# A change to a kernel

A Trainium2 kernel in Tile. Each change is traced through the code before it is run; then its result is given, and at the end why.

## The inputs

From the reference program:

~~~python
kernel_name = 'mk_adj_resnorm_d2_adj_256_572df4'
def setup_inputs(seed: int = 0):
    np.random.seed(seed)
    _w = jnp.asarray
    def _rec_inputs():
        import jax
        import jax.numpy as jnp
        _gk = jax.random.key(seed)
        x = -0.0002928 + 1 * jax.random.normal(jax.random.fold_in(_gk, 1), (16, 1024, 256), jnp.float32)
        _a = jax.random.bernoulli(jax.random.fold_in(_gk, 2), 0.015625, (1024, 1024))
        _a = jnp.logical_or(_a, jnp.swapaxes(_a, -1, -2))
        _a = jnp.logical_or(_a, jnp.eye(1024, dtype=bool))
        _af = _a.astype(jnp.float32)
        _af = _af * jax.random.uniform(jax.random.fold_in(_gk, 3), (1024, 1024), jnp.float32, 0.05, 5.06092)
        adj = _af
        return x, adj
    x, adj = _rec_inputs()
    def _L0_gnn_setup():
        import jax, jax.numpy as jnp
        import numpy as np
        HEADS = 4
        key = jax.random.key(seed)
        k1, k2, k3 = jax.random.split(key, 3)
        B, N, C = (16, 1024, 256)
        x = jax.random.normal(k1, (B, N, C), dtype=jnp.float32)
        para = jnp.ones((1, C, 32, 32), dtype=jnp.float32)
        adj = jax.random.normal(k2, (N, N), dtype=jnp.float32)
        kv_w = jax.random.normal(k3, (C, 2 * C), dtype=jnp.float32) * 0.02
        return {'x': x, 'para': para, 'adj': adj, 'kv_w': kv_w}
    _L0_gnn_all = _L0_gnn_setup()
    _L0_gnn_in = {k: v for k, v in _L0_gnn_all.items() if k in ('para', 'kv_w', )}
    del _L0_gnn_all
    def _L1_gnn_setup():
        import jax, jax.numpy as jnp
        import numpy as np
        N = 6890
        B = 32
        IN_DIM = 256
        HID_DIM = 128
        def _make_adj(key):
            a = jax.random.uniform(key, (N, N), dtype=jnp.float32)
            a = (a < 0.001).astype(jnp.float32)
            a = jnp.maximum(a, a.T)
            deg = jnp.sum(a, axis=1, keepdims=True)
            return a / jnp.maximum(deg, 1.0)
        def _graph_conv(x, adj, w_loop, w_neigh, b):
            loop = jnp.einsum('bnd,dh->bnh', x, w_loop)
            neigh = jnp.einsum('nm,bmh->bnh', adj, jnp.einsum('bnd,dh->bnh', x, w_neigh))
            return loop + neigh + b
        key = jax.random.key(seed)
        k = jax.random.split(key, 8)
        s1 = 1.0 / np.sqrt(IN_DIM)
        s2 = 1.0 / np.sqrt(HID_DIM)
        return {'x': jax.random.normal(k[0], (B, N, IN_DIM), dtype=jnp.float32), 'adj': _make_adj(k[1]), 'w1_loop': jax.random.normal(k[2], (IN_DIM, HID_DIM), dtype=jnp.float32) * s1, 'w1_neigh': jax.random.normal(k[3], (IN_DIM, HID_DIM), dtype=jnp.float32) * s1, 'b1': jnp.zeros((HID_DIM,), dtype=jnp.float32), 'w2_loop': jax.random.normal(k[4], (HID_DIM, IN_DIM), dtype=jnp.float32) * s2, 'w2_neigh': jax.random.normal(k[5], (HID_DIM, IN_DIM), dtype=jnp.float32) * s2, 'b2': jnp.zeros((IN_DIM,), dtype=jnp.float32)}
    _L1_gnn_all = _L1_gnn_setup()
    _L1_gnn_in = {k: v for k, v in _L1_gnn_all.items() if k in ('w1_loop', 'w1_neigh', 'b1', 'w2_loop', 'w2_neigh', 'b2', )}
    del _L1_gnn_all
    return {
        "x": x,
        "adj": adj,
        "L0_gnn_para": _L0_gnn_in["para"],
        "L0_gnn_kv_w": _L0_gnn_in["kv_w"],
        "L1_gnn_w1_loop": _L1_gnn_in["w1_loop"],
        "L1_gnn_w1_neigh": _L1_gnn_in["w1_neigh"],
        "L1_gnn_b1": _L1_gnn_in["b1"],
        "L1_gnn_w2_loop": _L1_gnn_in["w2_loop"],
        "L1_gnn_w2_neigh": _L1_gnn_in["w2_neigh"],
        "L1_gnn_b2": _L1_gnn_in["b2"],
    }
~~~

## The kernel

This version passes the check below. Parts that the changes do not touch are left out, as marked.

~~~python
import math
from contextlib import ExitStack
import concourse.bass as bass
import concourse.tile as tile
from concourse import mybir
from concourse.bass import ts
from concourse.masks import make_identity
from concourse._compat import with_exitstack
F32 = mybir.dt.float32
I32 = mybir.dt.int32
AF = mybir.ActivationFunctionType
ALU = mybir.AluOpType
# ... lines 13 to 28 left out
):
    nc = tc.nc
    B, N, C = x.shape
    P = 128
    NT = N // P
    NC = C // P
    HEADS = 4
    HD = C // HEADS
    HID = w1_loop.shape[1]
    FB = 512
    NJ = N // FB
# ... lines 40 to 45 left out
    ROWS = 31
    S = 32
    NB = N // S
    LIFT = 32.0
    UNITS = [(pair, j) for pair in range(NC) for j in range(NJ)]
    Q = P // S
    const = ctx.enter_context(tc.tile_pool(name="const", bufs=1))
    xpool = ctx.enter_context(tc.tile_pool(name="xpool", bufs=3))
    work = ctx.enter_context(tc.tile_pool(name="work", bufs=1))
    small = ctx.enter_context(tc.tile_pool(name="small", bufs=4))
    psum = ctx.enter_context(tc.tile_pool(name="psum", bufs=2, space=bass.MemoryType.PSUM))
    dram = ctx.enter_context(tc.tile_pool(name="dram", bufs=2, space=bass.MemoryType.DRAM))
    def big_psum(name):
        return psum.tile([P, N], F32, tag="big", name=name, bufs=3)
    def half_psum(name):
        return big_psum(name)[:, 0:FB]
    def bank_psum(name):
        return psum.tile([P, FB], F32, tag="bank", name=name, bufs=2)
    def load_x(b, name):
        xb = xpool.tile([P, NT, C], F32, tag="x", name=f"x_{name}")
        nc.sync.dma_start(out=xb, in_=x[b].rearrange("(t p) c -> p t c", p=P))
        return xb
    def row_tile(name):
        return work.tile([P, N], F32, tag="row", name=name, bufs=ROWS)
    def load_blocked(b, name):
        tiles = []
        for cc in range(NC):
            t = row_tile(f"xB_{name}_{cc}")
            for a in range(Q):
                c0 = cc * P + a * S
                nc.sync.dma_start(
                    out=t[a * S:(a + 1) * S, :].rearrange("k (bn r) -> k bn r", r=S),
                    in_=x[b, :, c0:c0 + S].rearrange("(bn k) r -> k bn r", k=S))
            tiles.append(t)
        return tiles
    x_first = xpool.tile([P, NT, C], F32, tag="x", name="x_0")
    kvw_sb = const.tile([P, NC, 2 * C], F32, name="kvw_sb")
# ... lines 83 to 85 left out
    for eng, cols in (nc.scalar, slice(0, C)), (nc.sync, slice(C, 2 * C)):
        eng.dma_start(out=kvw_sb[:, :, cols], in_=kv_w[:, cols].rearrange("(cc p) f -> p cc f", p=P))
    w1l_sb = const.tile([P, NC, HID], F32, name="w1l_sb")
    w1n_sb = const.tile([P, NC, HID], F32, name="w1n_sb")
    w2l_sb = const.tile([HID, C], F32, name="w2l_sb")
    w2n_sb = const.tile([HID, C], F32, name="w2n_sb")
    b1_sb = const.tile([HID, 1], F32, name="b1_sb")
    b2_sb = const.tile([P, C], F32, name="b2_sb")
    kv_sums = dram.tile([P, N], F32, tag="kv_sums", name="kv_sums", bufs=1)
    def sum_kv_weights():
        t = row_tile("kv_sums")
# ... lines 97 to 104 left out
    def load_weights():
# ... lines 106 to 110 left out
        nc.sync.dma_start(out=b2_sb, in_=b2.rearrange("(o f) -> o f", o=1).to_broadcast([P, C]))
# ... lines 112 to 115 left out
    ident = const.tile([P, P], F32, name="ident")
    make_identity(nc, ident)
    neg_half = const.tile([P, NB], F32, name="neg_half")
    nc.gpsimd.memset(neg_half, -0.5)
    ones_sb = const.tile([P, 1], F32, name="ones_sb")
    nc.gpsimd.memset(ones_sb, 1.0)
    fold = const.tile([P, Q, S], F32, name="fold")
# ... lines 123 to 128 stand in the diff
    far_adj = {n: dram.tile([2, P, N], F32, tag=f"adj_{n}", name=f"adjT_{n}", bufs=1)
               for n in (*QUARTERS.values(), 1, 2, 3, 4)}
    def fetch(n, name):
        rows = []
        for h in range(2):
            rows.append(row_tile(f"adj_{n}_{name}_{h}"))
            nc.sync.dma_start(out=rows[h], in_=far_adj[n][h])
        return rows
# ... lines 137 to 141 left out
    def fetch_quarters(name, ready=None):
        return {ij: (ready or {}).get(n) or fetch(n, name) for ij, n in QUARTERS.items()}
    def adj_block(i, j, k, quarters):
        return of_rows(quarters[i, j], k)
    def adj_sums(quarters, k):
        w11, w12, w21, w22 = (of_rows(quarters[ij], k) for ij in QUARTERS)
        t13, t24 = (row_tile(f"adjT_{n}_{k}") for n in (13, 24))
        t = {1: t13[:, 0:FB], 3: t13[:, FB:N], 2: t24[:, 0:FB], 4: t24[:, FB:N]}
# ... lines 150 to 155 left out
    def adj_blocked(mt):
        t = row_tile(f"adjB_{mt}")
        for a in range(Q):
            nc.sync.dma_start(
                out=t[a * S:(a + 1) * S, :].rearrange("k (bn r) -> k bn r", r=S),
                in_=adj[:, mt * P + a * S:mt * P + (a + 1) * S].rearrange("(bn k) r -> k bn r", k=S))
        return t
    def channel_major(blocked, name):
        dst = work.tile([P, NC, N], F32, tag="xT", name=name, bufs=2)
        for cc in range(NC):
            nc.vector.transpose(dst[:, cc, :], blocked[cc])
# ... lines 167 to 173 stand in the diff
                for cc in range(NC):
                    nc.tensor.transpose(pts[j][cc][:, ts(t - j * TJ, P)], xb[:, t, ts(cc, P)], ident)
            for cc in range(NC):
                (nc.vector.tensor_copy if cc else nc.scalar.copy)(xT[:, cc, ts(j, FB)], pts[j][cc])
# ... lines 178 to 184 stand in the diff
        for t in range(NT):
            nc.tensor.transpose(pc[:, ts(t, P)], c_col[:, t:t + 1].to_broadcast([P, P]), ident)
        c_row = work.tile([P, N], F32, tag="c_row", name="c_row_0")
        nc.scalar.copy(c_row, pc)
        return c_row
    def fold_sums(part, name, psum_tile=bank_psum):
        pm = psum_tile(f"{name}_ps")
        nc.tensor.matmul(pm[:, 0:NB], fold.rearrange("p a k -> p (a k)"), part[:, 0, :], start=True, stop=True)
# ... lines 193 to 210 stand in the diff
            nc.vector.bn_stats(st, xb[:, t, :])
            nc.vector.bn_aggr(mv[:, t, :], st)
    def reciprocal_deviation(mv, name, eps, count=NT):
        rstd = small.tile([P, NT], F32, tag="rstd", name=f"rstd_{name}", bufs=2)[:, 0:count]
        nc.vector.tensor_scalar_add(rstd, mv[:, :, 1], eps)
        nc.gpsimd.tensor_tensor(rstd, rstd, neg_half[:, 0:count], ALU.pow)
        return rstd
    def normalize(mv, rstd, xb, count=NT):
        for t in range(count):
            nc.vector.tensor_scalar(xb[:, t, :], xb[:, t, :], mv[:, t, 0:1], rstd[:, t:t + 1],
                                    op0=ALU.subtract, op1=ALU.mult)
    def layernorm(xb, name):
        mv = small.tile([P, NT, 2], F32, tag="mv", name=f"mv_{name}", bufs=2)
        statistics(mv, xb, range(NT), name)
        normalize(mv, reciprocal_deviation(mv, name, EPS), xb)
    def by_node(t):
        return t.rearrange("p (bn r) -> p bn r", r=S)
    class BlockedNorm:
        def __init__(self, xB, sums, name):
            self.xB, self.sums, self.name = xB, sums, name
        def mean(self):
            mean = small.tile([P, NB], F32, tag="mean", name=f"mean1_{self.name}", bufs=2)
            nc.vector.tensor_scalar_mul(mean, fold_sums(self.sums, f"sum1_{self.name}"), 1.0 / C)
            for cc in range(NC):
                x_cc = by_node(self.xB[cc])
                nc.vector.tensor_sub(x_cc, x_cc, mean.unsqueeze(2).to_broadcast([P, NB, S]))
        def squares(self):
            self.sq = [row_tile(f"sq_{self.name}_{cc}") for cc in range(NC)]
            for cc in range(NC):
                nc.scalar.activation(self.sq[cc], self.xB[cc], AF.Square)
        def sum_squares(self):
            self.part = small.tile([P, NC, NB], F32, tag="part", name=f"sq_part_{self.name}", bufs=2)
            for cc in range(NC):
                nc.vector.tensor_reduce(self.part[:, cc, :], by_node(self.sq[cc]), AX.X, ALU.add)
            join(self.part)
        def variance(self):
            self.rstd = small.tile([P, NB], F32, tag="rstd1", name=f"rstd1_{self.name}", bufs=2)
            nc.vector.tensor_scalar(self.rstd, fold_sums(self.part, f"sum2_{self.name}", half_psum), 1.0 / C, EPS,
                                    op0=ALU.mult, op1=ALU.add)
            nc.gpsimd.tensor_tensor(self.rstd, self.rstd, neg_half, ALU.pow)
        def scale(self):
            for cc in range(NC):
                x_cc = by_node(self.xB[cc])
                nc.vector.tensor_mul(x_cc, x_cc, self.rstd.unsqueeze(2).to_broadcast([P, NB, S]))
        def spread(self):
            self.x1T = channel_major(self.xB, f"x1T_{self.name}")
            self.nodes = nodes = dram.tile([N, C], F32, tag="x1d", name=f"x1d_{self.name}", bufs=3)
            for cc in range(NC):
                for a in range(Q):
                    c0 = cc * P + a * S
                    nc.sync.dma_start(out=nodes[:, c0:c0 + S].rearrange("(bn k) r -> k bn r", k=S),
                                      in_=by_node(self.xB[cc][a * S:(a + 1) * S, :]))
    def keys(b, xT, between=lambda: None):
        kT = work.tile([P, NC, N], F32, tag="kT", name=f"kT_{b}")
        for kb in range(NC):
            pk = big_psum(f"k_ps_{b}_{kb}")
            for j in range(NJ):
# ... lines 268 to 274 left out
    def value_group(b, v, xT, g, copy):
        per = FB // C
        pv = bank_psum(f"v_ps_{b}_{g}")
        for i in range(per):
            for cc in range(NC):
                nc.tensor.matmul(pv[:, ts(i, C)], xT[:, cc, ts(g * per + i, P)], kvw_sb[:, cc, C:2 * C],
                                 start=(cc == 0), stop=(cc == NC - 1))
        copy(v[:, g * per:(g + 1) * per, :], pv.rearrange("p (i c) -> p i c", c=C))
    def values(b, xT, copy=nc.scalar.copy, groups=NT * C // FB):
        v = work.tile([P, NT, C], F32, tag="v", name=f"v_{b}")
# ... lines 285 to 287 left out
    class KeysValues:
        def __init__(self, b, xT):
            self.b, self.xT = b, xT
        def sums(self):
            w11, w12, w21, w22 = (self.xT[:, cc, ts(j, FB)] for cc in range(NC) for j in range(NJ))
            t13, t24 = (row_tile(f"K_{self.b}_{k}") for k in range(2))
            t1, t3, t2, t4 = t13[:, 0:FB], t13[:, FB:N], t24[:, 0:FB], t24[:, FB:N]
# ... lines 295 to 299 left out
        def load(self):
            t = row_tile(f"kv_sums_{self.b}")
            nc.sync.dma_start(out=t, in_=kv_sums)
            self.a = []
            for k in range(2):
                a11, a21, a12, a22 = (kvw_sb[:, cc, ts(2 * k + kb, P)] for cc in range(NC) for kb in range(NC))
                s1, s2, s3, s4 = (t[:, ts(4 * k + n, P)] for n in range(4))
                self.a.append({1: a11, 2: a12, 3: s4, 4: a22, 5: s1, 6: s2, 7: s3})
        def key(self, n, dst, again=False):
            nc.tensor.matmul(dst, self.a[0][n], self.w[n], start=not again, stop=True, skip_group_check=again)
        def value(self, n, dst, again=False):
            for t in range(TJ):
                nc.tensor.matmul(dst[:, ts(t, P)], self.w[n][:, ts(t, P)], self.a[1][n],
                                 start=not again and t == 0, stop=True, skip_group_check=again or t > 0)
        def run(self, between=lambda: None, later=lambda: None):
            b = self.b
            kT = work.tile([P, NC, N], F32, tag="kT", name=f"kT_{b}")
            v = work.tile([P, NT, C], F32, tag="v", name=f"v_{b}")
            def copies(name):
                s12, s34 = (row_tile(f"{name}snap_{b}_{k}") for k in range(2))
                return s12[:, 0:FB], s12[:, FB:N], s34[:, 0:FB], s34[:, FB:N]
# ... lines 321 to 326 left out
            copy, add = nc.scalar.copy, nc.vector.tensor_add
# ... lines 328 to 334 left out
            add(kT[:, 0, 0:FB], p1, k_next)
            self.value(2, v_next)
            add(block(0, 0), tiles(y1), tiles(v_next))
# ... lines 338 to 352 left out
            add(kT[:, 1, FB:N], u3, p7)
            add(block(1, 1), tiles(z3), tiles(y7))
            self.key(3, k_first, again=True)
            copy(kT[:, 0, FB:N], k_first)
# ... lines 357 to 359 left out
            add(kT[:, 1, 0:FB], u1, k_next)
            self.value(4, v_next, again=True)
            add(block(1, 0), tiles(z1), tiles(v_next))
            return kT, v
    class Queries:
        def __init__(self, b, xb):
            self.b, self.xb = b, xb
            self.wg, self.adj = {}, {}
            self.pg = None
        def load(self, t):
            self.adj[t] = row_tile(f"adj_{self.b}_{t}")
            nc.sync.dma_start(out=self.adj[t], in_=adj[t * P:(t + 1) * P, :])
        def load_para(self):
            self.para = []
            for cb in range(NC):
                self.para.append(row_tile(f"para_{self.b}_{cb}"))
                nc.sync.dma_start(out=self.para[cb],
                                  in_=para[:, cb * P:(cb + 1) * P].rearrange("o p a b -> (o p) (a b)"))
        def weigh(self, t):
            self.likeness(t)
            self.times_adj(t)
# ... lines 381 to 387 stand in the diff
            nc.vector.scalar_tensor_tensor(wg, wg, 1.0, self.adj.pop(t), op0=ALU.add, op1=ALU.mult)
        def step(self, t):
            if t == 0:
                self.pg = [big_psum(f"g_ps_{self.b}_{cb}") for cb in range(NC)]
            wg = self.wg.pop(t)
            for cb in range(NC):
                for j in range(NJ):
                    nc.tensor.matmul(self.pg[cb][:, ts(j, FB)], self.xb[:, t, ts(cb, P)], wg[:, ts(j, FB)],
                                     start=(t == 0), stop=(t == NT - 1))
        def end(self):
            qT = work.tile([P, NC, N], F32, tag="qT", name=f"qT_{self.b}")
            for cb in range(NC):
                nc.vector.tensor_mul(qT[:, cb, :], self.pg[cb], self.para[cb])
                nc.scalar.activation(qT[:, cb, :], qT[:, cb, :], AF.Relu, scale=QSCALE)
            return qT
    class FastQueries(Queries):
        def __init__(self, b, xb):
            super().__init__(b, xb)
            self.T = {}
        def block(self, i, j):
            return self.xb[:, j * TJ:(j + 1) * TJ, ts(i, P)]
        def left(self, eng):
            s12, s34 = (row_tile(f"S_{self.b}_{k}").rearrange("p (s t c) -> p s t c", s=2, c=P) for k in range(2))
# ... lines 411 to 414 left out
            self.S = [s12[:, 0], s12[:, 1], s34[:, 0], s34[:, 1]]
        def right(self, k):
            lo, hi = self.wg[k], self.wg[TJ + k]
            h0, h1 = ts(0, FB), ts(1, FB)
            t12 = row_tile(f"T_{self.b}_{k}")
            if k % 2 == 0:
                self.t4 = row_tile(f"T4_{self.b}_{k}")
# ... lines 422 to 427 left out
        def pair(self, k):
# ... lines 429 to 431 left out
        def step(self, k, halfway=None, at=7):
# ... lines 433 to 437 left out
            lo, hi = self.wg.pop(k), self.wg.pop(TJ + k)
            t12, t4 = self.T.pop(k)
            h0, h1 = ts(0, FB), ts(1, FB)
            terms = {1: (self.block(0, 0), lo[:, h0]), 2: (self.block(0, 1), hi[:, h0]), 3: (self.S[3], hi[:, h1]),
                     4: (self.block(1, 1), t4), 5: (self.S[0], t12[:, h0]), 6: (self.S[1], t12[:, h1]),
                     7: (self.S[2], lo[:, h1])}
# ... lines 444 to 448 left out
        def end(self, between, aside):
            qT = work.tile([P, NC, N], F32, tag="qT", name=f"qT_{self.b}")
            u = row_tile(f"U_{self.b}")
            h0, h1 = ts(0, FB), ts(1, FB)
            p = self.p
            add = nc.vector.tensor_add
            p1 = row_tile(f"P1_{self.b}")[:, h0]
            nc.scalar.copy(p1, p[1])
            aside()
            add(u[:, h0], p1, p[6])
            add(qT[:, 0, h0], p1, p[2])
            add(u[:, h1], u[:, h0], p[7])
            add(qT[:, 1, h0], u[:, h1], p[4])
            between()
            add(qT[:, 1, h1], u[:, h1], p[5])
            add(u[:, h0], u[:, h0], p[5])
            add(qT[:, 0, h1], u[:, h0], p[3])
            self.qT = qT
            return qT
        def scale(self):
            for cb in range(NC):
                nc.vector.tensor_mul(self.qT[:, cb, :], self.qT[:, cb, :], self.para[cb])
                nc.scalar.activation(self.qT[:, cb, :], self.qT[:, cb, :], AF.Relu, scale=QSCALE)
    class Attention:
        def __init__(self, b, xB, qT, kT, v):
            self.b, self.xB, self.qT, self.kT, self.v = b, xB, qT, kT, v
# ... lines 475 to 481 stand in the diff
                name = f"s_{b}_{u}_{mt}"
                split = first is not None and (first + mt) % 4 == 2
                if split:
                    halves = [bank_psum(f"{name}_{s}") for s in range(2)]
                else:
                    ps = big_psum(name)
                    halves = [ps[:, ts(s, FB)] for s in range(2)]
                for s in range(2):
                    rows = slice(s * HD, (s + 1) * HD)
                    nc.tensor.matmul(halves[s], self.kT[rows, pair, ts(mt, P)], self.qT[rows, pair, ts(j, FB)],
                                     start=True, stop=True)
                pr = row_tile(f"pr_{b}_{u}_{mt}")
                if split:
                    for s in range(2):
                        nc.scalar.activation(pr[:, ts(s, FB)], halves[s], AF.Exp)
# ... lines 497 to 516 stand in the diff
            prs = self.pr.pop(u)
            for mt in range(NT):
                for s in range(2):
                    nc.tensor.matmul(pav[s * HD:(s + 1) * HD, :],
                                     self.v[:, mt, pair * P + s * HD:pair * P + (s + 1) * HD],
                                     prs[mt][:, ts(s, FB)], start=(mt == 0), stop=(mt == NT - 1))
            self.o[u] = pav
            if turned:
                self.turn(u)
        def turn(self, u):
            name, pav = f"o_{self.b}_{u}", self.o[u]
            self.o[u] = work.tile([P, FB], F32, tag="o", name=name) if u % 2 else row_tile(name)[:, 0:FB]
            nc.vector.transpose(self.o[u], pav)
        def add(self, *units):
            b, half = self.b, FB // S
            u0, n = units[0], len(units)
            pd = bank_psum(f"den_ps_{b}_{u0}")
            den = pd[:, 0:2 * half * n]
            part = [self.parts.pop(u) for u in units][0]
            nc.tensor.matmul(den, fold.rearrange("p a k -> p (a k)"),
                             part[:, u0 % 2:u0 % 2 + n, :].rearrange("p u k -> p (u k)"), start=True, stop=True)
            den = den.rearrange("p (u s h) -> p u s h", u=n, s=2)
            rden = self.rden[:, u0 * half:(u0 + n) * half].rearrange("p (u h) -> p u h", u=n)
            for s in range(2):
                rows = slice(s * HD, (s + 1) * HD)
                nc.vector.reciprocal(rden[rows], den[rows, :, s, :])
            for k, u in enumerate(units):
                pair, j = UNITS[u]
                o = by_node(self.o.pop(u))
                nc.vector.tensor_mul(o, o, rden[:, k, :].unsqueeze(2).to_broadcast([P, half, S]))
                dst = by_node(self.xB[pair][:, ts(j, FB)])
                nc.vector.tensor_add(dst, dst, o)
                nc.vector.tensor_reduce(self.sums[:, pair, ts(j, half)], dst, AX.X, ALU.add)
            if u == len(UNITS) - 1:
                join(self.sums)
        def watch(self):
# ... lines 553 to 555 left out
    def safe_attention(b, xb, qT, kT, v):
        for pair in range(NC):
            for j in range(NJ):
                pav = bank_psum(f"zav_{b}_{pair}_{j}")
                den = small.tile([P, TJ, 2], F32, tag="den", name=f"zden_{b}_{pair}_{j}", bufs=2)
                for s in range(2):
                    rows = slice(s * HD, (s + 1) * HD)
                    probs = []
                    for i in range(TJ):
                        t = j * TJ + i
                        ps = big_psum(f"zs_{b}_{pair}_{t}_{s}")
                        for mj in range(NJ):
                            nc.tensor.matmul(ps[:, ts(mj, FB)], qT[rows, pair, ts(t, P)],
                                             kT[rows, pair, ts(mj, FB)], start=True, stop=True)
                        nmax = small.tile([P, 1], F32, tag="nmax", name=f"znmax_{b}_{pair}_{t}_{s}")
                        nc.vector.tensor_reduce(nmax, ps, AX.X, ALU.max, negate=True)
                        pr = row_tile(f"zpr_{b}_{pair}_{t}_{s}")
                        nc.scalar.activation(pr, ps, AF.Exp, bias=nmax, accum_out=den[:, i, s:s + 1])
                        probs.append(pr)
                    for mt in range(NT):
                        pt = big_psum(f"zpT_ps_{b}_{pair}_{j}_{s}_{mt}")
                        for i in range(TJ):
                            nc.tensor.transpose(pt[:, ts(i, P)], probs[i][:, ts(mt, P)], ident)
                        pT = work.tile([P, FB], F32, tag="row", name=f"zpT_{b}_{pair}_{j}_{s}_{mt}", bufs=ROWS)
                        nc.vector.tensor_copy(pT, pt[:, 0:FB])
                        nc.tensor.matmul(pav[rows, :], v[:, mt, pair * P + s * HD:pair * P + (s + 1) * HD], pT,
                                         start=(mt == 0), stop=(mt == NT - 1))
                oT = row_tile(f"zoT_{b}_{pair}_{j}")[:, 0:FB]
                nc.scalar.copy(oT, pav)
                rden = small.tile([P, TJ, 2], F32, tag="zrden", name=f"zrden_{b}_{pair}_{j}", bufs=2)
                nc.vector.reciprocal(rden, den)
                po = bank_psum(f"zo_ps_{b}_{pair}_{j}")
                for i in range(TJ):
                    nc.tensor.transpose(po[:, ts(i, P)], oT[:, ts(i, P)], ident)
                for i in range(TJ):
                    t = j * TJ + i
                    for s in range(2):
                        cols = slice(pair * P + s * HD, pair * P + (s + 1) * HD)
                        nc.vector.scalar_tensor_tensor(
                            xb[:, t, cols], po[:, i * P + s * HD:i * P + (s + 1) * HD], rden[:, i, s:s + 1],
                            xb[:, t, cols], op0=ALU.mult, op1=ALU.add)
    def blocked_of(xb, name):
        tiles = []
        for cc in range(NC):
            t = row_tile(f"x1B_{name}_{cc}")
            dst = t.rearrange("p (t i r) -> p t i r", i=Q, r=S)
            for i in range(Q):
                for a in range(Q):
                    c0 = cc * P + a * S
                    nc.sync.dma_start(out=dst[a * S:(a + 1) * S, :, i, :], in_=xb[i * S:(i + 1) * S, :, c0:c0 + S])
            tiles.append(t)
        return tiles
    class GraphConv:
        def __init__(self, b, xT, nodes=None, x=None):
            self.b, self.xT, self.nodes, self.x = b, xT, nodes, x
        def load_x(self):
            self.x = xpool.tile([P, NT, C], F32, tag="x", name=f"x1_{self.b}")
            nc.sync.dma_start(out=self.x, in_=self.nodes.rearrange("(t p) c -> p t c", p=P))
        def inner(self):
# ... lines 615 to 620 left out
            self.t1 = row_tile(f"t1_{b}").rearrange("p (t f) -> p t f", f=HID)
# ... lines 622 to 626 left out
        def relu(self, j, src):
            if j == 0:
                self.h1T = row_tile(f"h1T_{self.b}")
            nc.scalar.activation(self.h1T[:, ts(j, FB)], src, AF.Relu, bias=b1_sb, scale=1.0 / LIFT)
        def first(self, quarters, between=None):
            for j in range(NJ):
                ph = half_psum(f"h1_ps_{self.b}_{j}")
                self.loop(ph, j, start=True)
                for mt in range(NT):
                    if (j, mt) == (0, TJ) and between:
                        between()
                    nc.tensor.matmul(ph, self.t1[:, mt, :], adj_block(mt // TJ, j, mt % TJ, quarters),
                                     start=False, stop=(mt == NT - 1))
                self.relu(j, ph)
        def turn_blocks(self):
            h1B = row_tile(f"h1B_{self.b}")
            nc.vector.transpose(h1B, self.h1T)
            self.h1d = dram.tile([N, HID], F32, tag="h1d", name=f"h1d_{self.b}", bufs=2)
# ... lines 645 to 651 left out
        def turn(self, j):
            if j == 0:
                self.h1 = row_tile(f"h1_{self.b}")
            pt = half_psum(f"h1n_ps_{self.b}_{j}")
            for i in range(TJ):
                nc.tensor.transpose(pt[:, ts(i, P)], self.h1T[:, ts(j * TJ + i, P)], ident)
            nc.scalar.copy(self.h1[:, ts(j, FB)], pt)
# ... lines 659 to 697 left out
        def finish_aside(self, dst):
            shift = small.tile([P, NT], F32, tag="shift", name=f"shift_{self.b}", bufs=1)
            nc.vector.scalar_tensor_tensor(shift, self.mv[:, :, 0], -1.0, self.rstd, op0=ALU.mult, op1=ALU.mult)
            for t in range(NT):
                nc.scalar.activation(self.x[:, t, :], self.x[:, t, :], AF.Identity, bias=shift[:, t:t + 1],
                                     scale=self.rstd[:, t:t + 1])
            nc.sync.dma_start(out=dst.rearrange("(t p) c -> p t c", p=P), in_=self.x)
        def ending(self, dst, quarters, aside):
            per = FB // C
            parts, banks = [], {}
            def leave(g, mv, rstd, aside=True):
                rows = self.x[:, g * per:(g + 1) * per, :]
                if aside:
# ... lines 711 to 713 left out
                    for i in range(per):
                        nc.scalar.activation(rows[:, i, :], rows[:, i, :], AF.Identity, bias=shift[:, i:i + 1],
                                             scale=rstd[:, i:i + 1])
# ... lines 717 to 742 left out
    class Joined:
        def __init__(self, c1, c2):
            self.c1, self.c2, self.b = c1, c2, c1.b
            self.far = {}
        def fetch(self, *names):
            for n in names:
                self.far[n] = fetch(n, self.b)
        def left(self, eng):
            t1 = [self.c1.t1[:, j * TJ:(j + 1) * TJ, :] for j in range(2)]
            h1 = [self.c2.h1[:, ts(j, FB)].rearrange("p (t f) -> p t f", f=HID) for j in range(2)]
            s12, s34 = (row_tile(f"R_{self.b}_{k}").rearrange("p (s t f) -> p s t f", s=2, f=HID) for k in range(2))
# ... lines 754 to 758 left out
        def product(self, n, dst, start=False, again=False):
            rows = self.far[{1: "00", 2: "10", 3: "11", 4: 4, 5: 1, 6: 2, 7: 3}[n]]
            for k in range(TJ):
                nc.tensor.matmul(dst, self.x[n][:, k, :], of_rows(rows, k),
                                 start=(start and k == 0), stop=(k == TJ - 1), skip_group_check=again)
        def run(self, between=None):
            c1, c2, b = self.c1, self.c2, self.b
            between = between or {}
            def turn_to(n):
                for f in between.get(n, ()):
                    f()
            first, third, second = (half_psum(f"hu_ps_{b}_{i}") for i in range(3))
            s12, s34 = (row_tile(f"snap_{b}_{k}") for k in range(2))
            p1, u1, u3, p7 = s12[:, 0:FB], s12[:, FB:N], s34[:, 0:FB], s34[:, FB:N]
            c1.loop(third, 0, start=True)
            self.product(1, first, start=True)
            nc.scalar.copy(p1, first)
            turn_to(1)
            self.product(2, third)
            nc.vector.tensor_add(p1, p1, third)
            turn_to(2)
            self.product(6, first, again=True)
            nc.scalar.copy(u1, first)
            c1.relu(0, p1)
            turn_to(6)
            self.product(7, second, start=True)
            nc.scalar.copy(p7, second)
            turn_to(7)
            self.product(5, first, again=True)
            nc.scalar.copy(u3, first)
            turn_to(5)
            self.product(4, second, again=True)
            c2.uT = row_tile(f"uT_{c2.b}")
            nc.vector.tensor_add(c2.uT[:, 0:FB], u1, second)
            nc.gpsimd.tensor_add(c2.uT[:, FB:N], u3, p7)
            turn_to(4)
            c1.loop(first, 1, again=True)
            self.product(3, first, again=True)
            c1.relu(1, first)
            turn_to(3)
    def run():
        idle = bank_psum("idle")
        for _ in range(16):
            nc.tensor.transpose(idle[:, 0:P], ident, ident)
        xT, c_col = prepare_first(x_first)
# ... lines 804 to 809 left out
        tiles = {mt: adj_blocked(mt) for mt in (0, TJ, 1)}
        load_weights()
        def first_weights():
            q.c_row, q.c_col = first_row(c_col), c_col
# ... lines 814 to 820 left out
        xb = load_x(1, "1")
        quarters = {ij: [] for ij in QUARTERS}
        def turn_adj(mts):
            for mt in mts:
                i, k = mt // TJ, mt % TJ
                src = tiles.pop(mt)
                for j in range(NJ):
                    if k % 2 == 0:
                        quarters[i, j].append(row_tile(f"adjT_{i}{j}_{k // 2}"))
# ... lines 830 to 844 left out
        for b in range(B):
            more = b + 1 < B
            att = Attention(b, xB, qT, kT, v)
            c1, c2, c3 = (convs.get(b - k) for k in (1, 2, 3))
            both = Joined(c1, c2) if c2 else None
            if c1 and more:
                xb, blocked = coming
            if c2:
                c2.load_h1()
            if more:
                q = (FastQueries if c1 else Queries)(b + 1, xb)
            def load_next():
                nonlocal coming
                if b + 2 < B:
                    coming = load_x(b + 2, str(b + 2)), load_blocked(b + 2, str(b + 2))
# ... lines 860 to 863 left out
            def two_units(pair, before_first=lambda: None, before_second=lambda: None):
                u = NJ * pair
                att.outputs(u, half_psum, turned=False)
                before_first()
                att.turn(u)
                att.outputs(u + 1, turned=False)
                before_second()
                att.turn(u + 1)
            if more and not c1:
                for u in range(len(UNITS)):
                    att.scores(u)
                    if u:
                        att.add(u - 1)
                    att.outputs(u)
                    if u == 2:
                        for t in range(3):
# ... lines 880 to 891 stand in the diff
                att.add(0)
                att.outputs(1)
                for t in (0, TJ):
                    q.load(t)
                c1.inner()
                q.left(nc.gpsimd)
# ... lines 898 to 901 left out
                c1.first(quarters, lambda: (att.add(1), adj_sums(quarters, 1), adj_sums(quarters, 2), weigh_first()))
                c1.turn_blocks()
                att.scores(2)
                att.outputs(2)
# ... lines 906 to 909 left out
                att.scores(3)
                for t in (2, TJ + 2, 3, TJ + 3):
                    q.load(t)
                for t in (2, TJ + 2, 3, TJ + 3):
                    q.likeness(t)
                q.right(1)
# ... lines 916 to 934 stand in the diff
                          2: (lambda: att.add(0, 1),),
                          6: (lambda: q.likeness(0), lambda: c3 and c3.moments()),
                          7: (lambda: q.likeness(TJ),),
                          5: (weigh_first,),
                          4: (lambda: c3 and c3.finish(out[b - 3]),)})
                c2.last()
                c1.turn_blocks()
                att.both_scores(1)
# ... lines 943 to 946 left out
                    q.likeness(t)
                def weigh_second():
                    q.times_adj(1)
                    q.times_adj(TJ + 1)
                    q.right(1)
                two_units(1, before_second=weigh_second)
# ... lines 953 to 961 stand in the diff
                for t in range(3, NT):
                    q.load(t)
                for t in range(3, NT):
                    q.likeness(t)
                tiles[2] = adj_blocked(2)
                q.times_adj(3)
# ... lines 968 to 970 left out
                att.add(3)
                att.watch()
                for mt in (3, 5, 6, 7):
                    tiles[mt] = adj_blocked(mt)
# ... lines 975 to 978 left out
                norm.mean()
# ... lines 980 to 982 left out
                norm.squares()
                norm.sum_squares()
# ... lines 985 to 988 left out
                norm.variance()
# ... lines 990 to 993 left out
                kT, v = kv.run(later=lambda: (norm.scale(), norm.spread(), turn_adj((2, 3))))
                turn_adj((5, 6, 7))
            elif more:
                q.pair(2)
                q.step(0)
                q.step(1, lambda: att.add(*((2, 3) if both else (3,))), 5)
                q.pair(3)
                q.step(2, norm.mean)
# ... lines 1002 to 1004 left out
                qT = q.end(norm.sum_squares, norm.squares)
                xB = load_blocked(b + 1, f"a{b + 1}")
                load_next()
                kT, v = kv.run(norm.variance, q.scale)
                att.watch()
                if not c2:
                    adj_sums(quarters, 3)
                norm.scale()
                norm.spread()
            else:
                c2.load_x()
                both.fetch("00", "10", 2, 3)
# ... lines 1017 to 1024 stand in the diff
            convs[b] = GraphConv(b, norm.x1T, norm.nodes)
        c1, c2, c3, c4 = (convs[B - k] for k in (1, 2, 3, 4))
        both = Joined(c1, c2)
        both.fetch("00", "10", 2, 3, 1, 4, "11")
        quarters = fetch_quarters("e", both.far)
        c2.load_x()
        c1.inner()
        both.left(nc.vector)
# ... lines 1033 to 1035 left out
        both.run({2: (c3.moments,), 7: (lambda: c3.finish(out[B - 3]),), 4: (lambda: c1.turn(0),)})
        c2.last()
        c1.turn(1)
        c2.moments()
        c1.ending(out[B - 1], quarters, lambda: c2.finish_aside(out[B - 2]))
    with tc.manual_schedule():
        run()
    good = small.tile([P, 2], F32, tag="good", name="good", bufs=1)
    ext = small.tile([P, 2], F32, tag="ext", name="ext", bufs=1)
# ... lines 1045 to 1049 left out
    pn = bank_psum("good_ps")
    nc.tensor.matmul(pn[0:1, 0:1], good[:, 0:1], ones_sb, start=True, stop=True)
    n_good = small.tile([1, 1], I32, tag="n_good", name="n_good", bufs=1)
    nc.vector.tensor_copy(n_good, pn[0:1, 0:1])
    count = nc.values_load(n_good[0:1, 0:1])
    with tc.If(count < P):
        with tc.For_i(0, B, 1) as b:
# ... lines 1057 to 1063 stand in the diff
                q.weigh(t)
                q.step(t)
            q.load_para()
            safe_attention("z", xb, q.end(), kT, v)
            layernorm(xb, "za")
            conv = GraphConv("z", channel_major(blocked_of(xb, "z"), "x1T_z"), x=xb)
            quarters = fetch_quarters("z")
            conv.inner()
            conv.first(quarters)
            for j in range(NJ):
                conv.turn(j)
# ... lines 1075 to 1081 left out
def kernel(**inputs):
# ... lines 1083 to 1089 left out
    for name in _INS:
        a = _np.ascontiguousarray(inputs[name])
        arrays[f"in_{name}_dram"] = a
        args.append(nc.dram_tensor(f"in_{name}_dram", a.shape, _mybir.dt.from_np(a.dtype), kind="ExternalInput").ap())
    for i, (shape, dtype) in enumerate(_OUTS):
        dt = _mybir.dt.from_np(_np.dtype(dtype))
        args.append(nc.dram_tensor(f"out_{i}_dram", shape, dt, kind="ExternalOutput").ap())
# ... lines 1097 to 1101 left out
~~~

## The check

Each version is built for the chip and then run in the instruction-level simulator with its race detector on. The run must end, and the outputs must be finite and agree with the reference within bounds. A version can fail by a data race, a semaphore race, a deadlock, NaN or inf, wrong values, a read of memory that it has not written, or a refusal by the build. The simulator fills memory that was never written with NaN and refuses most reads of bytes that still belong to an earlier tile. Tile gives a tile its slot at its first write; tiles of one tag take their slots in the order in which the code first writes them, while other ready work may be reordered; a deadlock over slots is found when the kernel is built.

## Change 1, to the kernel above

~~~diff
--- before.py
+++ after.py
@@ -123,6 +123,10 @@
     nc.vector.tensor_reduce(fold[:, 0, :], ident.rearrange("p (i k) -> p k i", k=S), AX.X, ALU.add)
     for a in range(1, Q):
         nc.vector.tensor_copy(fold[:, a, :], fold[:, 0, :])
+    c_sums = const.tile([P, S + NT], F32, name="c_sums")
+    nc.gpsimd.memset(c_sums, 0.0)
+    squares = [c_sums[:, 0:S], c_sums[:, NT:NT + S]]
+    taken = []
     rden_min = const.tile([P, B], F32, name="rden_min")
     rden_max = const.tile([P, B], F32, name="rden_max")
     QUARTERS = {(0, 0): "00", (0, 1): "01", (1, 0): "10", (1, 1): "11"}
@@ -167,7 +171,7 @@
         return dst
     def prepare_first(xb):
         xT = work.tile([P, NC, N], F32, tag="xT", name="xT_0", bufs=2)
-        c_col = small.tile([P, NT], F32, tag="c_col", name="c_col_0", bufs=2)
+        c_col = small.tile([P, NT], F32, tag="c_col", name="c_col_0", bufs=1)
         pts = [[half_psum(f"xT_ps_0_{cc}") for cc in range(NC)], [bank_psum(f"xT_ps_1_{cc}") for cc in range(NC)]]
         for j in range(NJ):
             for t in range(j * TJ, (j + 1) * TJ):
@@ -178,7 +182,6 @@
         for j in range(NJ):
             rows = slice(j * TJ, (j + 1) * TJ)
             nc.vector.tensor_reduce(c_col[:, rows], xb[:, rows, :], AX.X, ALU.add)
-        nc.vector.tensor_scalar_mul(c_col, c_col, 1.0 / C)
         return xT, c_col
     def first_row(c_col):
         pc = big_psum("mean_ps")
@@ -193,18 +196,29 @@
         return pm[:, 0:NB]
     def join(part):
         nc.vector.tensor_add(part[:, 0, :], part[:, 0, :], part[:, 1, :])
-    def means(q, xb, name):
-        c_col = small.tile([P, NT], F32, tag="c_col", name=f"c_col_{name}", bufs=2)
-        for t in range(NT):
-            nc.scalar.activation(xb[:, t, :], xb[:, t, :], AF.Identity, accum_out=c_col[:, t:t + 1])
-        nc.gpsimd.tensor_scalar_mul(c_col, c_col, 1.0 / C)
-        line = dram.tile([1, N], F32, tag="line", name=f"line_{name}")
-        nc.sync.dma_start(out=line.rearrange("o (t p) -> p (o t)", p=P), in_=c_col)
-        q.c_col = c_col
-        def row():
-            q.c_row = work.tile([P, N], F32, tag="c_row", name=f"c_row_{name}")
-            nc.sync.dma_start(out=q.c_row, in_=line.to_broadcast([P, N]))
-        return row
+    class NodeSums:
+        def __init__(self, q, xb, name):
+            self.q, self.name = q, name
+            self.square = squares[len(taken) % 2]
+            taken.append(name)
+            q.c_col = self.square[:, 0:NT]
+            for t in range(NT):
+                nc.scalar.activation(xb[:, t, :], xb[:, t, :], AF.Identity, accum_out=self.square[:, t:t + 1])
+        def turn(self):
+            self.turned = small.tile([P, S], F32, tag="mean", name=f"c_turned_{self.name}", bufs=2)
+            nc.vector.transpose(self.turned, self.square)
+        def line(self):
+            self.nodes = dram.tile([1, N], F32, tag="line", name=f"line_{self.name}")
+            dst = self.nodes.rearrange("o (t a r) -> a (o t) r", a=Q, r=S)
+            for a in range(Q):
+                nc.sync.dma_start(out=dst[a], in_=self.turned[a * S:a * S + NT, :])
+        def row(self):
+            self.q.c_row = work.tile([P, N], F32, tag="c_row", name=f"c_row_{self.name}")
+            nc.sync.dma_start(out=self.q.c_row, in_=self.nodes.to_broadcast([P, N]))
+        def all(self):
+            self.turn()
+            self.line()
+            self.row()
     def statistics(mv, xb, ts_, name):
         for t in ts_:
             st = small.tile([P, nc.vector.BN_STATS_DIM], F32, tag="st", name=f"st_{name}_{t}")
@@ -381,7 +395,7 @@
         def likeness(self, t):
             wg = row_tile(f"wg_{self.b}_{t}")
             nc.scalar.activation(wg, self.c_row, AF.Abs, bias=self.c_col[:, t:t + 1], scale=-1.0)
-            nc.scalar.activation(wg, wg, AF.Tanh, scale=-0.5)
+            nc.scalar.activation(wg, wg, AF.Tanh, scale=-0.5 / C)
             self.wg[t] = wg
         def times_adj(self, t):
             wg = self.wg[t]
@@ -475,7 +489,7 @@
             self.parts, self.o, self.pr = {}, {}, {}
             self.rden = small.tile([P, len(UNITS) * FB // S], F32, tag="rden", name=f"rden_{b}", bufs=2)
             self.sums = small.tile([P, NC, NB], F32, tag="sums", name=f"sums_{b}", bufs=2)
-        def scores(self, u, first=None):
+        def scores(self, u, first=None, summed=True):
             b, (pair, j) = self.b, UNITS[u]
             self.pr[u] = prs = []
             for mt in range(NT):
@@ -497,20 +511,29 @@
                 else:
                     nc.scalar.activation(pr, ps, AF.Exp)
                 prs.append(pr)
+                if summed:
+                    self.collect(u, mt)
+            if summed:
+                self.partial(u)
+        def collect(self, u, *mts):
+            prs = self.pr[u]
+            for mt in mts:
                 if mt == 1:
-                    acc = row_tile(f"acc_{b}_{u}")
-                    nc.vector.tensor_add(acc, prs[0], pr)
+                    self.acc = row_tile(f"acc_{self.b}_{u}")
+                    nc.vector.tensor_add(self.acc, prs[0], prs[1])
                 elif mt > 1:
-                    nc.vector.tensor_add(acc, acc, pr)
+                    nc.vector.tensor_add(self.acc, self.acc, prs[mt])
+        def partial(self, u):
+            b = self.b
             accB = row_tile(f"accB_{b}_{u}")
-            nc.vector.transpose(accB, acc)
+            nc.vector.transpose(accB, self.acc)
             if u % 2 == 0:
                 self.part = small.tile([P, 2, N // S], F32, tag="den_part", name=f"den_part_{b}_{u}", bufs=2)
             nc.vector.tensor_reduce(self.part[:, u % 2, :], by_node(accB), AX.X, ALU.add)
             self.parts[u] = self.part
-        def both_scores(self, pair):
+        def both_scores(self, pair, summed=True):
             for j in range(NJ):
-                self.scores(NJ * pair + j, j * NT)
+                self.scores(NJ * pair + j, j * NT, summed or j == 0)
         def outputs(self, u, psum_tile=bank_psum, turned=True):
             b, (pair, j) = self.b, UNITS[u]
             pav = psum_tile(f"av_{b}_{u}")
@@ -880,12 +903,11 @@
                             q.load(t)
                             q.weigh(t)
                     if u == 0:
-                        means(q, xb, str(b + 1))()
+                        NodeSums(q, xb, str(b + 1)).all()
             elif more and not both:
                 att.scores(0)
                 att.outputs(0)
-                row = means(q, xb, str(b + 1))
-                row()
+                NodeSums(q, xb, str(b + 1)).all()
                 kv = KeysValues(b + 1, channel_major(blocked, f"xT_{b + 1}"))
                 att.scores(1)
                 kv.sums()
@@ -916,19 +938,26 @@
                 att.add(2)
                 att.outputs(3)
             elif more:
-                att.both_scores(0)
-                row = means(q, xb, str(b + 1))
+                att.both_scores(0, summed=False)
+                nodes = NodeSums(q, xb, str(b + 1))
+                att.collect(1, 1, 2, 3)
+                nodes.turn()
+                att.collect(1, *range(4, NT))
+                att.partial(1)
                 both.fetch("00", "10")
                 c2.load_x()
-                row()
                 def next_xT():
                     ready["xT"] = channel_major(blocked, f"xT_{b + 1}")
                 two_units(0, before_second=next_xT)
                 kv = KeysValues(b + 1, ready["xT"])
                 kv.sums()
+                both.fetch(2, 3)
+                nodes.line()
+                both.fetch(1)
+                nodes.row()
                 for t in (0, TJ):
                     q.load(t)
-                both.fetch(2, 3, 1, 4, "11")
+                both.fetch(4, "11")
                 c1.inner()
                 both.left(nc.gpsimd)
                 both.run({1: (lambda: q.left(nc.gpsimd),),
@@ -953,9 +982,9 @@
             else:
                 att.both_scores(0)
                 two_units(0)
-                att.add(0, 1)
                 att.both_scores(1)
                 two_units(1)
+                att.add(0, 1)
             norm = BlockedNorm(xB, att.sums, str(b))
             if more and not c1:
                 kv = KeysValues(b + 1, ready["xT"])
@@ -1017,8 +1046,8 @@
                 c1.inner()
                 both.left(nc.gpsimd)
                 both.fetch(1, 4, "11")
-                both.run({1: (lambda: att.add(2, 3), att.watch), 2: (norm.mean, norm.squares, norm.sum_squares), 7: (norm.variance,),
-                          5: (norm.scale, norm.spread)})
+                both.run({1: (lambda: att.add(2, 3), att.watch), 6: (norm.mean, norm.squares, norm.sum_squares),
+                          5: (norm.variance,), 4: (norm.scale, norm.spread)})
                 c1.turn(0)
                 c2.last()
                 c1.turn(1)
@@ -1057,7 +1086,7 @@
             xb = load_x(b, "z")
             xT = channel_major(load_blocked(b, "z"), "xT_z")
             q = Queries("z", xb)
-            means(q, xb, "z")()
+            NodeSums(q, xb, "z").all()
             kT, v = keys("z", xT), values("z", xT)
             for t in range(NT):
                 q.load(t)
~~~

### Trace

1. The hunks, in order.
 - Constants: new `c_sums` [P, 40], zeroed by GpSimd, viewed as two 32-column `squares` at columns 0 and 8, plus the list `taken`.
 - `prepare_first`: tag `c_col` goes to one buffer, and the 1/C scaling is dropped.
 - `means` becomes `NodeSums`: sums into a square, a transpose into tag `mean`, four DMAs to `line`, a broadcast DMA to `c_row`.
 - `likeness`: Tanh scale `-0.5 / C`.
 - `scores`: split into `collect` and `partial`, with a `summed` flag.
 - The three uses in the batch loop move to `NodeSums`; in the steady branch the fetches are reordered.
 - Last-batch branch: `att.add(0, 1)` moves behind `two_units(1)`.
 - Last-batch `both.run`: the norm callbacks move to later products.
 - Fallback loop: uses `NodeSums`.

2. Are all bytes of a square written before the transpose reads them? Square 0 is columns 0..31 and square 1 is 8..39. `nc.gpsimd.memset(c_sums, 0.0)` covers 0..39. Sums land in 0..7 or 8..15. Square 0 also covers the other square's sums, but those only reach transposed rows 8..15 of each block, and the DMA takes `self.turned[a * S:a * S + NT, :]`, rows 0..7. The overlapping accesses are to one tracked tile, so they get waits. No NaN and no foreign value follows.

3. Is the node order right? The Trainium skill's VectorE page says that this transpose works in independent 32×32 blocks, so turned[32a+t, r] = square[32a+r, t], the sum of node 128t+32a+r. `"o (t a r) -> a (o t) r"` with a=4, r=32 places that value at 128t+32a+r. For a=3, t=7, r=31 the index is 896+96+31 = 1023. All 1024 positions are filled once by the four DMAs.

4. Is the scale consistent? `c_col` and `c_row` both hold raw sums, the first batch included (`first_row` transposes raw `c_col`). |C·d|·(−0.5/C) = −0.5·|d|. The printed reader that uses both together is `likeness`. Consistent.

5. Can a square be rewritten while still in use? `taken` alternates, so batch b+1 and batch b+3 share one. The likeness calls for b+1 are issued before the later `NodeSums`, and the WAR is tracked. Fallback: `taken` has 15 entries (B−1), so z uses square 1; its columns 16..39 remain zero.

6. Tag `mean`, two buffers: `turned` [P, 32] matches `mean` [P, NB], NB = 32. In a steady batch, turned(b+1) is written first and mean(b) next; turned(b+2) then needs the slot of turned(b+1), whose last readers are the `line` DMAs, issued in the batch before. No cycle.

7. Does the split of `scores` keep the sums? With `summed` true, mt=0 does nothing, mt=1 adds prs[0] and prs[1], and mt=2..7 add one each. For `both_scores(0, summed=False)`, unit 0 is summed because `j == 0`; unit 1 then gets `collect(1, 1, 2, 3)`, `collect(1, *range(4, NT))` and `partial(1)`. `self.pr[1]` is popped only in `outputs(1)`, later. `self.acc` of unit 0 is consumed by its `partial` before unit 1 assigns a new one. `self.part` made at u=0 serves u=1. Values hold.

8. Row slots in the steady branch: the order load 0, load TJ, 2, 3, 1, 4, 11 becomes 2, 3, 1, load 0, load TJ, 4, 11. The same seven requests follow `kv.sums`, and before names 4 and 11 the held set is the same. `nodes.line` precedes `nodes.row`, and both precede `q.likeness(0)` at product 6. Closed on the printed lines; the full row count cannot be formed because lines are left out.

9. The last-batch branch now reads: `att.both_scores(0)`, `two_units(0)`, `att.both_scores(1)`, `two_units(1)`, `att.add(0, 1)`. Which tiles remain held between? `den_part` has `bufs=2`, and the parts for units 0/1 and 2/3 take one slot each, so that fits. What about the outputs? `turn` has `self.o[u] = work.tile([P, FB], F32, tag="o", name=name) if u % 2 else row_tile(name)[:, 0:FB]`. Odd units use tag `o` with no `bufs` argument, and the pool is `tc.tile_pool(name="work", bufs=1)`. There is one slot.

10. Run by hand. `two_units(0)`: `att.turn(0)` takes a row; `att.turn(1)` writes `o_{b}_1` into the sole `o` slot. Its readers are in `add`: `o = by_node(self.o.pop(u))`, then `tensor_mul(o, o, ...)` and `tensor_add(dst, dst, o)`. Before the change those came ahead of `two_units(1)`. Now `two_units(1)` calls `att.turn(2)` (a row) and then `att.turn(3)`, whose first write `nc.vector.transpose(self.o[u], pav)` asks for the same `o` slot. The release of `o_{b}_1` depends on all its accessors, including the VectorE instructions of `add(0, 1)`, issued after `turn(3)`.

11. Could `add(0, 1)` slip ahead of `turn(3)`? Both are VectorE work, and the whole of `run()` stands under `with tc.manual_schedule():`, which by its name keeps the written order. In the written order, the transpose waiting for the slot would hold back the `add` that frees it. A scheduler free to reorder could find `add(0, 1)` ready, since it needs nothing from unit 3; that is the only escape. In the steady branch the callback `2: (lambda: att.add(0, 1),)` runs before `both_scores(1)`, so the cycle exists only in the last batch.

12. The remaining move: `run` turns in the order 1, 2, 6, 7, 5, 4, 3, so `norm.mean` at 6, `variance` at 5 and `scale`/`spread` at 4 still follow `add(2, 3)` at 1, which joins the sums.

13. Weighing: the new sum path closes in values, coverage and slots. The moved `att.add(0, 1)` leaves `o_{b}_1` alive across the first write of `o_{b}_3` in a one-slot tag, with its only release behind that write on the same queue. The forecast is a slot deadlock found at the build, provided that the manual schedule keeps the written order.

Verdict before the run: it deadlocks (chance of passing: 7 in 100).

### Result

The version deadlocked.

~~~text
DeadlockException: Deadlock detected!
Tile o_15_3_11894 (needed by I-11895, InstStreamTranspose from kernel.py::552) is waiting for a slot of tag 'o' of pool 'work' (bufs=1); all of that tag's slots are held by o_15_1_11745.
Tile den_ps_15_2_11973 (needed by I-11974, InstMatmult from kernel.py::559) is waiting for a slot of tag 'bank' of pool 'psum' (bufs=2); all of that tag's slots are held by av_15_3_11877, den_ps_15_0_11896.
If the tiles on a line above must be live at the same time, raise bufs= for their tag or give some of them another tag.
  line 1126, in kernel: with _tile.TileContext(nc) as tc:
~~~

## Trying a fix

Steps 9 to 11 found it: `o_15_3` waits at I-11895 for the one `o` slot, held by `o_15_1`. The `bank` line follows: `av_15_3` and `den_ps_15_0` await VectorE reads queued behind that transpose. The repair must issue `att.add(0, 1)` before `att.turn(3)`; `before_second` does.

~~~diff
--- before.py
+++ after.py
@@ -984,6 +984,5 @@
                 two_units(0)
                 att.both_scores(1)
-                two_units(1)
-                att.add(0, 1)
+                two_units(1, before_second=lambda: att.add(0, 1))
             norm = BlockedNorm(xB, att.sums, str(b))
             if more and not c1:
~~~

`add(0, 1)` now reads `o_15_1` before `turn(3)` writes `o_15_3`, and it stays behind the scores of units 2 and 3. `den_ps_15_0` sits beside `av_15_3`: two banks, two slots. Rows requested up to `turn(3)` match the failing run. The hidden risk is the moved norm callbacks: at product 5 `variance` takes a `big` slot beside `first` and `second`, three of three, since `third` was read earlier. The fallback loop is also untried. Chance of passing: 88 in 100.

The patched version passed the check.

The pass confirms that the order frees the one `o` slot in time. The patch cures the fault and still runs the add after `both_scores(1)`; it gives up only its place behind `turn(3)`. "Must issue" is too strong: the message also offers a larger `bufs`. "Await VectorE reads queued behind that transpose" fits `den_ps_15_0`; `av_15_3` is read by the transpose itself. The patched version was not run on a chip.

## Why change 1 failed

The deciding rule stands in the check's description and the code: tiles of one tag are first written in the written order, and in this build VectorE's work kept that order as well, so with one slot the last use of one tile has to be issued ahead of the next tile's first write. Before the change, `att.add(0, 1)` stood ahead of `att.both_scores(1)`, and so ahead of both turns in `two_units(1)`.

On a chip. The build stops while the instructions are being ordered, so no program exists and nothing reaches a chip.

The trace in hindsight. The forecast was right, and steps 9 and 10 decided it. Step 11 left a doubt, that `manual_schedule` "by its name keeps the written order"; the result agrees with that reading, since the add's VectorE work did not slip ahead. “Both are VectorE work” in step 11 leaves out the add's matmul, which runs on TensorE and had taken a `bank` slot for `den_ps_15_0` while the transpose waited. The trace did not foresee the second waiting tile, in tag `bank`. Step 8 could not form the row count because of left-out lines; the patched version, which keeps the new fetch order, settles it for the check. Nothing printed shows that the run entered the block under `tc.If(count < P)`, so the pass does not settle the fallback part of step 5.

To carry over. When a consumer call is moved later past another producer, list the tags whose tiles it releases and check, where the written order is kept, that the tiles still held and those now first written before it do not outnumber the tag's slots.
